# Cross-attention over context and latents, then a top-2 routed expert FFN

A Trainium2 kernel in raw Bass, and a series of changes to it. Each change is traced through the code, then its result is given.

The kernel is written engine by engine, with explicit semaphores, in two stages. `attention` runs bodies for `Batch(-2)` to `Batch(NB)`; each body overlaps the normalisation of one batch, the K, Q and V projections of another, the attention of a third and the output, norm and gate of a fourth, and many buffers have two halves chosen by batch parity. At the start the vector engine splits `wkv` and `wout`, staged inside `v_sb`, into high and low parts, so that the K, V and output projections each sum three partial products; `w_ready` tells the other engines when the split is over. `routed_ffn` ranks the tokens per expert into `TILES` = 35 tiles of 256 slots, gathers their rows with gpsimd, runs two matmul layers per tile and scatters the results into `y_rows`. The sync engine awaits both `y_stored` semaphores, then loads the rows back two batches at a time and stores `out`.

## The inputs

The reference program's inputs, by name, type and shape:

~~~text
x: float32 [32, 112, 256]
ctx_1024: float32 [32, 375, 256]
g_xattn: float32 [1]
g_ffn: float32 [1]
L0_xattn_ln_m_g: float32 [256]
L0_xattn_ln_m_b: float32 [256]
L0_xattn_ln_l_g: float32 [256]
L0_xattn_ln_l_b: float32 [256]
L0_xattn_Wq: float32 [256, 1024]
L0_xattn_Wkv: float32 [256, 2048]
L0_xattn_Wout: float32 [1024, 256]
L0_ffn_gate_w: float32 [256, 8]
L0_ffn_w1: float32 [8, 256, 1024]
L0_ffn_b1: float32 [8, 1024]
L0_ffn_w2: float32 [8, 1024, 256]
L0_ffn_b2: float32 [8, 256]
~~~

## The kernel

This version passes the check below. Parts that the changes do not touch are left out, as marked.

~~~python
import concourse.bass as bass
from concourse import mybir
from contextlib import ExitStack
F32 = mybir.dt.float32
F32R = mybir.dt.float32r
F16 = mybir.dt.float16
I32 = mybir.dt.int32
U32 = mybir.dt.uint32
ALU = mybir.AluOpType
ACT = mybir.ActivationFunctionType
AX = mybir.AxisListType
NB, LQ, LC, D = 32, 112, 375, 256
H, DH = 16, 64
LK = LC + LQ
LKP = LK + LK % 2
KD = D // 128
CT, CP = 3, LC // 3
NP = H // 2
KT = 4
INNER = H * DH
E, TOPK, F = 8, 2, 1024
EPS = 1e-5
ROWS = 256
TILES = (NB * LQ * TOPK + E * (ROWS - 1)) // ROWS
X_SCALE = 1024.0
UNITS = 20
class Batch:
    def __init__(self, at, i=None, step=0):
        self.at, self.i, self.step = at, i, step
    def __call__(self, per, extra=0):
        fixed = self.at * per + extra
        return fixed if self.i is None else self.i * (self.step * per) + fixed
    def has(self, offset):
        return self.i is not None or 0 <= self.at + offset < NB
    def halves(self, offset, per):
        fixed = per * ((self.at + offset) // 2 + 1)
        return fixed if self.i is None else self.i * (self.step // 2 * per) + fixed
    def parity(self, offset):
        return (self.at + offset) % 2
def batches(engine, body):
    for b in range(-2, 3):
        body(Batch(b))
    with engine.Fori(0, (NB - 6) // 2) as i:
        body(Batch(3, i, 2))
        body(Batch(4, i, 2))
    for b in range(NB - 3, NB + 1):
        body(Batch(b))
# ... lines 48 to 64 left out
def first_unit(b):
    if b.i is None and b.at == -2:
        return 0
    return b(UNITS, 2 + UNITS)
def before(b):
    return Batch(b.at - 1, b.i, b.step)
def lag_batch(b):
    return b.i is not None or b.at >= 1
def prev_pair(b, j):
    return b.has(0) if j >= 1 else lag_batch(b)
def pv_pair(b, j):
    return b.has(0) if j >= 2 else lag_batch(b)
def o_pair(b, j):
    return b.has(0) if j >= 3 else lag_batch(b)
def unit_number(b, kind, index):
    n = [u[:2] for u in units_of(b)].index((kind, index))
    return first_unit(b) + n + 1, (n + first_unit(Batch(0))) % 2
def attention(nc, x, ctx_in, g_x, ln_m_g, ln_m_b, ln_l_g, ln_l_b, wq, wkv, wout, gate_w, x2_out, xn_out, top_v, top_i, ident, w1, w2, peaks):
    with ExitStack() as st:
        sb = lambda name, shape, dt=F32: st.enter_context(nc.sbuf_tensor(name, shape, dt))
        sem = lambda name: st.enter_context(nc.semaphore(name))
        bank = lambda name: st.enter_context(nc.psum_tensor(name, [128, 512], F32))
# ... lines 87 to 145 left out
        out_done = sem("out_done"); x2_done = sem("x2_done"); stats2_done = sem("stats2_done"); rstd2_done = sem("rstd2_done")
        xn_done = sem("xn_done"); xnt_done = sem("xnt_done"); xnt_copied = sem("xnt_copied"); logits_done = sem("logits_done")
        logits_copied = sem("logits_copied"); top_done = sem("top_done"); stored = [sem("stored0"), sem("stored1")]
        block = st.enter_context(nc.Block())
        v_flat = v_sb[:, :, :, :].rearrange("p a b c -> p (a b c)")
        stage = v_flat[:, 0:KD * 2 * INNER].rearrange("p (k n) -> p k n", k=KD)
        stage_out = v_flat[:, KD * 2 * INNER:KD * 2 * INNER + NP * D].rearrange("p (j n) -> p j n", j=NP)
        @block.sync
        def _(sp):
            sp.dma_start(stage, wkv.rearrange("(k p) n -> p k n", p=128)).then_inc(w_loaded, 16)
            for n, a in enumerate((ln_m_g, ln_m_b, ln_l_g, ln_l_b)):
                sp.dma_start(affine[:, n, :], a.rearrange("(k p) -> p k", p=128), allow_slow_non_contiguous=True).then_inc(small_loaded, 16)
            sp.dma_start(tanh_g[:, :], g_x.partition_broadcast(128)).then_inc(small_loaded, 16)
            sp.dma_start(gate_sb[:, :, :], gate_w.rearrange("(k p) e -> p k e", p=128)).then_inc(small_loaded, 16)
            def load(b, off):
                s = b.parity(off)
                c = b(1, off)
                cx = ctx_in[c] if isinstance(c, int) else ctx_in[bass.ds(c, 1)].rearrange("o n d -> (o n) d")
                xx = x[c] if isinstance(c, int) else x[bass.ds(c, 1)].rearrange("o n d -> (o n) d")
                sp.dma_start(ctx_sb[0:CP, s], cx.rearrange("(t p) d -> p t d", p=CP)).then_inc(ctx_loaded[s], 16)
                sp.dma_start(x_sb[0:LQ, s], xx).then_inc(ctx_loaded[s], 16)
            load(Batch(0), 0)
            load(Batch(0), 1)
            sp.dma_start(wq_sb[:, :, :], wq.rearrange("(k p) n -> p k n", p=128)).then_inc(small_loaded, 16)
            sp.dma_start(stage_out, wout.rearrange("(j p) n -> p j n", p=128)).then_inc(small_loaded, 16)
            def body(b):
                if b.has(3) and not (b.i is None and b.at < -1):
                    sp.wait_ge(norm_done, b(1, 2))
                    load(b, 3)
                if b.has(0):
                    if lag_batch(b):
                        sp.wait_ge(peak_done, b(1))
                    for n, w in enumerate((w1, w2)):
                        rows = w.rearrange("e a b -> (e a) b")
                        each = rows.shape[0] // NB
                        part = rows[b.at * each:(b.at + 1) * each] if b.i is None else rows[bass.ds(b(each), each)]
                        part = part.rearrange("r (a n) -> (r a) n", n=512) if n == 0 else part.rearrange("(r a) n -> r (a n)", a=2)
                        sp.dma_start(w_part[:, n], part).then_inc(part_loaded, 16)
                    s = b.parity(0)
                    if b.at >= 2:
                        sp.wait_ge(x2_done, b(1, -1))
                    c = b(1)
                    xx = x[c] if isinstance(c, int) else x[bass.ds(c, 1)].rearrange("o n d -> (o n) d")
                    sp.dma_start(res_sb[0:LQ, s], xx).then_inc(res_loaded[s], 16)
                if b.has(-1) and not (b.i is None and b.at < 1):
                    s = b.parity(-1)
                    c = b(1, -1)
                    o1, o2 = (t[c] if isinstance(c, int) else t[bass.ds(c, 1)].rearrange("o n d -> (o n) d") for t in (x2_out, xn_out))
                    sp.wait_ge(x2_done, b(1))
                    sp.dma_start(o1, x2_sb[0:LQ, s]).then_inc(stored[s], 16)
                    sp.wait_ge(xn_done, b(1))
                    sp.dma_start(o2, xn_sb[0:LQ, s]).then_inc(stored[s], 16)
            batches(sp, body)
            for s in stored:
                sp.wait_ge(s, NB // 2 * 32)
        @block.gpsimd
        def _(pool):
# ... lines 203 to 205 left out
            pool.affine_select(out=ident[:, :], in_=ident[:, :], compare_op=ALU.not_equal, fill=1.0, base=0,
                               pattern=[[-1, 128]], channel_multiplier=1).then_inc(pool_step, 1)
            pool.memset(kv_f[:, :, LK:LKP], 0.0).then_inc(pool_step, 1)
            for s in range(2):
# ... lines 210 to 215 left out
            N = CT + 1
            r = lambda a, k=None: rstd[0:CP, a * N:(a + 1) * N] if k is None else rstd[0:LQ, a * N + CT:a * N + CT + 1]
            COUNT = 8
            def normalise(b, op, done):
                s = b.parity(2)
                rows_c = ctx_sb[0:CP, s] if op == ALU.subtract else norm_sb[0:CP, 0:CT]
                rows_l = x_sb[0:LQ, s] if op == ALU.subtract else norm_sb[0:LQ, CT]
                if op == ALU.subtract:
                    col_c, col_l = moments[0:CP, 0:CT, 0:1], moments[0:LQ, CT, 0:1]
                else:
                    col_c, col_l = rstd[0:CP, CT + 1:2 * CT + 1][:, :, None], rstd[0:LQ, 2 * CT + 1:2 * CT + 2]
                pool.tensor_tensor(norm_sb[0:CP, 0:CT], rows_c, col_c.broadcast_to((CP, CT, D)), op)
                pool.tensor_tensor(norm_sb[0:LQ, CT], rows_l, col_l.broadcast_to((LQ, D)), op).then_inc(done, 1)
            def body(b):
                step = lambda n: b(COUNT, 2 * COUNT + 10 + n)
                s = b.parity(2)
                for j in range(NP):
# ... lines 233 to 265 left out
                    if b.has(2) and j in (5, 7):
                        k = (j - 5) // 2
                        pool.wait_ge(kvhi_done, b(2, 4 + k + 1))
                        pool.tensor_tensor(kv_lo[:, s, k], kv_f[:, k], kv_hi[:, s, k].bitcast(F32), ALU.subtract).then_inc(kvlo_done, 1)
            batches(pool, body)
        @block.scalar
        def _(act):
            act.wait_ge(small_loaded, 16 * 8)
            act.activation(tanh_g[:, :], tanh_g[:, :], ACT.Tanh).then_inc(tanh_done, 1)
            def q_high(b, j):
                done, k = unit_number(b, "Q", j)
                act.wait_ge(proj_done, done)
                for r in range(2):
                    last = act.activation(q_hi[0:64, 8 * j + r:8 * j + 8:2], proj_ps[k][64 * r:64 * r + 64, 0:4 * LQ].rearrange("p (m q) -> p m q", m=4),
                                          ACT.Copy, scale=float(DH) ** -0.5)
                last.then_inc(kq_hi, 1)
            def q_again(tensor, j):
                act.activation(tensor[64:128, 8 * j:8 * j + 8], tensor[0:64, 8 * j:8 * j + 8].bitcast(F32), ACT.Copy).then_inc(q_copied, 1)
            def body(b):
                for j in range(NP):
# ... lines 286 to 306 left out
                    if prev_pair(b, j):
                        act.wait_ge(pt_done, b(H, 2 * j - 1))
                        act.activation(pt_sb[:, (j - 1) % 2, 0], pt_ps[0][:, 0:KT * LQ].rearrange("p (t q) -> p t q", t=KT), ACT.Copy).then_inc(pt_copied[0], 1)
                    if b.has(2) and j in (5, 7):
                        k = (j - 5) // 2
                        act.wait_ge(kv_affine, b(2, 4 + k + 1))
                        act.activation(kv_hi[:, b.parity(2), k], kv_f[:, k], ACT.Copy).then_inc(kvhi_done, 1)
                    if b.has(1):
                        done, k = unit_number(b, "V", j)
                        act.wait_ge(proj_done, done)
                        t, half_ = j % KT, j // KT
                        rows = 128 if t < KT - 1 else LKP - 128 * (KT - 1)
                        if b.i is None and b.at == -1 and j == 0:
                            act.wait_ge(w_ready, 2)
                        act.activation(v_sb[0:rows, b.parity(1), t, half_ * 512:half_ * 512 + 512], proj_ps[k][0:rows, :], ACT.Copy).then_inc(v_copied, 1)
                    if b.has(1) and j == 6:
                        act.wait_ge(kq_hi, b(10, 10 + 7))
                        q_again(q_hi, 0)
                    if b.has(1) and j == 7:
                        act.wait_ge(kq_lo, b(10, 10 + 7))
                        q_again(q_lo, 0)
                    if b.has(0) and j == 0:
                        act.wait_ge(kq_hi, b(10, 10))
                        q_again(q_hi, 1)
                    if b.has(0) and j == 1:
                        act.wait_ge(kq_lo, b(10, 10))
                        q_again(q_lo, 1)
            batches(act, body)
        @block.vector
        def _(dve):
            dve.wait_ge(w_loaded, 16)
            for k in range(KD):
                dve.tensor_copy(wkv_hi[:, k], stage[:, k]).then_inc(w_hi_done, 1)
            for k in range(KD):
                dve.wait_ge(w_hi_done, k + 1)
                dve.tensor_tensor(wkv_lo[:, k], stage[:, k], wkv_hi[:, k].bitcast(F32), ALU.subtract).then_inc(w_hi_done, 1)
            dve.wait_ge(small_loaded, 16 * 8)
            dve.tensor_copy(wout_hi[:, :, :], stage_out).then_inc(w_hi_done, 1)
            dve.wait_ge(w_hi_done, 5)
            dve.tensor_tensor(wout_lo[:, :, :], stage_out, wout_hi[:, :, :].bitcast(F32), ALU.subtract).then_inc(w_hi_done, 1)
            dve.wait_ge(w_hi_done, 6)
            for s in range(2):
                dve.memset(v_sb[96:128, s, KT - 1], 0.0).then_inc(w_ready, 1)
            dve.wait_ge(set_up, 1)
            dve.wait_ge(small_loaded, 16 * 8)
            dve.wait_ge(tanh_done, 1)
            def q_low(b, j):
                dve.wait_ge(kq_hi, b(10, 10 + (7 if j == 0 else 10)))
                k = unit_number(b, "Q", j)[1]
                for r in range(2):
                    last = dve.scalar_tensor_tensor(out=q_lo[0:64, 8 * j + r:8 * j + 8:2], in0=proj_ps[k][64 * r:64 * r + 64, 0:4 * LQ].rearrange("p (m q) -> p m q", m=4),
                                                    scalar=float(DH) ** -0.5, in1=q_hi[0:64, 8 * j + r:8 * j + 8:2].bitcast(F32), op0=ALU.mult, op1=ALU.subtract)
                last.then_inc(kq_lo, 1)
            def body(b):
                s = b.parity(2)
                sl = b.parity(-1)
                for j in range(NP):
                    if lag_batch(b) and j == 3:
                        dve.wait_ge(out_done, b(1))
                        dve.wait_ge(res_loaded[sl], b.halves(-1, 16))
                        if b.i is not None or b.at >= 3:
                            dve.wait_ge(stored[sl], b.halves(-3, 32))
                        dve.scalar_tensor_tensor(out=x2_sb[0:LQ, sl], in0=tail_ps[0:LQ, 0:D], scalar=tanh_g[0:LQ, 0:1], in1=res_sb[0:LQ, sl],
                                                 op0=ALU.mult, op1=ALU.add).then_inc(x2_done, 1)
                        dve.wait_ge(x2_done, b(1))
                        dve.bn_stats(stats2[0:LQ, :], x2_sb[0:LQ, sl]).then_inc(stats2_done, 1)
                    if lag_batch(b) and j == 7:
# ... lines 374 to 381 left out
                    if b.has(0):
                        for h in range(2):
                            dve.wait_ge(scores_done, b(H, 2 * j + h + 1))
                            dve.tensor_reduce(neg_max[0:LQ, j % 2, h:h + 1], scores_ps[h][0:LQ, 0:LK], AX.X, ALU.max, negate=True).then_inc(max_done, 1)
                    if b.has(2) and j == 1:
                        for t in range(CT + 1):
# ... lines 388 to 394 left out
                    if o_pair(b, j):
                        dve.wait_ge(o_high, b(NP, j - 2))
                        dve.tensor_tensor(o_lo[:, b.parity(0 if j >= 3 else -1), (j - 3) % NP], pv_ps[:, 0:LQ],
                                          o_hi[:, b.parity(0 if j >= 3 else -1), (j - 3) % NP].bitcast(F32), ALU.subtract).then_inc(o_copied, 1)
                    if b.has(0) and j == 0:
                        q_low(before(b), 1)
                    if b.has(1) and j == 6:
                        q_low(b, 0)
                    if b.has(2) and j in (5, 7):
# ... lines 404 to 409 left out
                        dve.tensor_scalar(kv_f[:, k, LC:LK], proj_ps[n][:, LC:LK], affine[:, 2, k:k + 1], affine[:, 3, k:k + 1], ALU.mult, ALU.add)
                        dve.tensor_scalar(lat_f[:, s, k], proj_ps[n][:, LC:LK], affine[:, 2, k:k + 1], affine[:, 3, k:k + 1], ALU.mult, ALU.add).then_inc(kv_affine, 1)
                    if lag_batch(b) and j == 7:
                        dve.wait_ge(top_done, b(2, -1))
# ... lines 414 to 420 left out
                    if prev_pair(b, j):
                        dve.wait_ge(pt_done, b(H, 2 * j))
                        dve.tensor_copy(pt_sb[:, (j - 1) % 2, 1], pt_ps[1][:, 0:KT * LQ].rearrange("p (t q) -> p t q", t=KT)).then_inc(pt_copied[1], 1)
                    if b.has(1):
                        idx = 10 + (j + 1 if j < 6 else j + 2)
# ... lines 426 to 437 left out
                    if b.has(0) and j == 2:
                        dve.wait_ge(part_loaded, b(32, 32))
                        c = b(1)
                        dve.tensor_reduce(peaks[:, c] if isinstance(c, int) else peaks[:, bass.ds(c, 1)].rearrange("p o w -> p (o w)"), w_part[:, :, :], AX.X, ALU.max, apply_absolute_value=True).then_inc(peak_done, 1)
                    if lag_batch(b) and j == 4:
                        dve.wait_ge(rstd2_done, b(2))
                        dve.tensor_scalar(xn_sb[0:LQ, sl], x2_sb[0:LQ, sl], moments2[0:LQ, 0:1], rstd2[0:LQ, 1:2], ALU.subtract, ALU.mult).then_inc(xn_done, 1)
                    if lag_batch(b) and j == 7:
                        c = b(1, -1)
# ... lines 447 to 451 left out
        def _(pe):
            pe.wait_ge(set_up, 1)
            def free(kind, idx):
                sem_ = {"K": kq_lo, "Q": kq_lo, "V": v_copied, "T": kv_affine}[kind]
                pe.wait_ge(sem_, idx)
            def body(b):
# ... lines 458 to 461 left out
                def take():
                    i = pos[0]
                    pos[0] += 1
                    back = i + len(earlier) - 2
                    if back >= 0:
                        free(seq[back][0], seq[back][2])
                    return proj_ps[i % 2]
                def three(out, lhs, rhs):
                    n = 0
                    for k in range(KD):
                        for a, c in ((0, 0), (0, 1), (1, 0)):
                            last = nc.tensor.matmul(out, lhs(a, k), rhs(c, k), start=(n == 0), stop=(n == 3 * KD - 1))
                            n += 1
                    return last
                for j in range(NP):
                    if b.has(0):
# ... lines 478 to 482 left out
                        for h in range(2):
                            if j or lag_batch(b):
                                pe.wait_ge(exp_done, b(H, 2 * j + h - 1))
                            for n, part in enumerate((q_hi, q_lo)):
                                last = nc.tensor.matmul(scores_ps[h][0:LQ, 0:LKP], part[:, 2 * j + h], k_both[:, 2 * j + h], start=(n == 0), stop=(n == 1))
                            last.then_inc(scores_done, 1)
                    if b.has(1):
                        s1 = b.parity(1)
                        if j == 0:
                            pe.wait_ge(kvlo_done, b(2, 4))
                            if b.i is None and b.at == -1:
                                pe.wait_ge(w_ready, 2)
                        ps = take()
                        three(ps[:, 0:LKP], lambda a, k: (wkv_hi, wkv_lo)[a][:, k, j * 128:j * 128 + 128],
                              lambda c, k: (kv_hi, kv_lo)[c][:, s1, k]).then_inc(proj_done, 1)
                    if prev_pair(b, j):
                        for h in range(2):
                            pe.wait_ge(p_ready, b(H, 2 * j - 1 + h))
                            if j >= 2 or lag_batch(b):
                                pe.wait_ge(pt_copied[h], b(NP, j - 1))
                            for t in range(KT):
                                last = nc.tensor.transpose(pt_ps[h][:, t * LQ:(t + 1) * LQ], p_sb[0:LQ, (j - 1) % 2, h, t * 128:(t + 1) * 128], ident[0:LQ, 0:LQ])
                            last.then_inc(pt_done, 1)
                    if b.has(1):
                        t, half_ = j % KT, j // KT
                        rows = 128 if t < KT - 1 else LKP - 128 * (KT - 1)
                        ps = take()
                        three(ps[0:rows, :], lambda a, k: (kv_hi, kv_lo)[a][:, s1, k, t * 128:t * 128 + rows],
                              lambda c, k: (wkv_hi, wkv_lo)[c][:, k, INNER + half_ * 512:INNER + half_ * 512 + 512]).then_inc(proj_done, 1)
                    if pv_pair(b, j):
                        p = (j - 2) % NP
# ... lines 514 to 518 left out
                        if j >= 3 or lag_batch(b):
                            pe.wait_ge(o_copied, b(NP, j - 2))
                        for t in range(KT):
                            for h in range(2):
                                n = 2 * p + h
                                last = nc.tensor.matmul(pv_ps[64 * h:64 * h + 64, 0:LQ], v_sb[:, sv, t, n * DH:(n + 1) * DH], pt_sb[:, (j - 2) % 2, h, t],
                                                        start=(t == 0), stop=(t == KT - 1))
                        last.then_inc(pv_done, 1)
                    if lag_batch(b):
                        sl = b.parity(-1)
                        if j == 2:
                            pe.wait_ge(o_copied, b(NP))
                            if b.i is not None or b.at >= 2:
                                pe.wait_ge(logits_copied, b(1, -1))
                            for p in range(NP):
                                for n, (oo, ww) in enumerate(((o_hi, wout_hi), (o_hi, wout_lo), (o_lo, wout_hi))):
                                    last = nc.tensor.matmul(tail_ps[0:LQ, 0:D], oo[:, sl, p], ww[:, p], start=(p == n == 0), stop=(p == NP - 1 and n == 2))
                            last.then_inc(out_done, 1)
                        if j == 5:
                            pe.wait_ge(xn_done, b(1))
                            for k in range(KD):
                                last = nc.tensor.transpose(tail_ps[:, k * LQ:(k + 1) * LQ], xn_sb[0:LQ, sl, k * 128:(k + 1) * 128], ident[0:LQ, 0:LQ])
                            last.then_inc(xnt_done, 1)
                        if j == 6:
                            pe.wait_ge(xnt_copied, b(1))
                            for k in range(KD):
                                last = nc.tensor.matmul(tail_ps[0:LQ, 256:256 + E], xnt_sb[:, k], gate_sb[:, k], start=(k == 0), stop=(k == KD - 1))
                            last.then_inc(logits_done, 1)
                    if b.has(2) and j in (4, 6):
# ... lines 548 to 562 left out
def routed_ffn(nc, g_x, w1, b1, w2, b2, x2_in, xn_in, out, y_rows, top_v, top_i, peaks):
    NTOK = NB * TOPK
    with ExitStack() as st:
        sb = lambda name, shape, dt=F32: st.enter_context(nc.sbuf_tensor(name, shape, dt))
        sem = lambda name: st.enter_context(nc.semaphore(name))
        bank = lambda name: st.enter_context(nc.psum_tensor(name, [128, 512], F32))
        KF = F // 128
# ... lines 570 to 574 left out
        N_HALF = 2 * TILES
# ... lines 576 to 581 left out
        GB, NG = 2, 4
        GROUPS = NB // GB
# ... lines 584 to 606 left out
        slot = sb("slot", [128, E, NB])
        picked = sb("picked", [128, TOPK, E, NB])
        token_f = picked[:, :, :, :].rearrange("p k e b -> p (k e b)")[:, 0:14 * TILES].rearrange("p (a s) -> p a s", a=7)
        slot_f = sb("slot_f", [128, TOPK, NB])
        slot_i = sb("slot_i", [128, TOPK, NB], I32)
        high_i = sb("high_i", [128, TOPK, NB], I32)
        high_f = sb("high_f", [128, TOPK, NB])
        low_f = sb("low_f", [128, TOPK, NB])
        columns = sb("columns", [128, 128])
        token_no = sb("token_no", [128, 2, NB // 2])
        token_i = sb("token_i", [128, 2 * TILES], I32)
        y_row_i = sb("y_row_i", [128, 2 * TILES], I32)
        spare_row = sb("spare_row", [128, 2 * TILES])
        top_f = sb("top_f", [128, TOPK, NB])
        count_f = sb("count_f", [128, E])
        count_i = sb("count_i", [128, 2, E], I32)
        tiles_f = sb("tiles_f", [128, E])
        tile_end = sb("tile_end", [128, E])
        slot_start = sb("slot_start", [128, E])
        ones = sb("ones", [128, 128])
        before_me = sb("before_me", [128, 128])
        tile_no = sb("tile_no", [1, TILES])
        tile_acc = sb("tile_acc", [1, 2, TILES])
        tile_expert = sb("tile_expert", [1, TILES], I32)
        weight = sb("weight", [128, TOPK, NB])
        ratio = sb("ratio", [128, 3, NB])
        tanh_f = sb("tanh_f", [128, 1])
# ... lines 634 to 652 left out
            def __init__(self, at, i=None):
                self.at, self.i = at, i
            def __call__(self, per, extra=0):
                fixed = self.at * per + extra
                return fixed if self.i is None else self.i * (2 * per) + fixed
            def halves(self, per, offset=0):
                fixed = per * ((self.at + offset) // 2 + 1)
                return fixed if self.i is None else self.i * per + fixed
            def has(self, offset):
                return self.i is not None or 0 <= self.at + offset < TILES
        def tiles(engine, body):
            for t in range(-2, 2):
                body(Tile(t))
            n = (TILES - 4) // 2
            with engine.Fori(0, n) as i:
                body(Tile(2, i))
                body(Tile(3, i))
            for t in range(2 + 2 * n, TILES):
                body(Tile(t))
        def row(tensor, c):
            return tensor[c] if isinstance(c, int) else tensor[bass.ds(c, 1)].rearrange("o p a d -> (o p) a d")
        UNIT_COUNT = 4 * E
        slots_of_stage = stage[:, :, :].rearrange("p s (h n) -> p (s h) n", h=2)
        def unit_source(u):
            e, n = u // 4, u % 2
            if u % 4 < 2:
                return w1[e, n * 128:(n + 1) * 128]
            return w2[e, n * F // 2:(n + 1) * F // 2].rearrange("(c p) d -> p c d", p=128)
        def staged(u):
            part = slots_of_stage[:, u % 4]
            return part if u % 4 < 2 else part.rearrange("p (c d) -> p c d", d=D)
        def split(u, a):
            e, n = u // 4, u % 2
            if u % 4 < 2:
                return (w1_hi, w1_lo)[a][:, n, e]
            return (w2_hi, w2_lo)[a][:, n * KF // 2:(n + 1) * KF // 2, e]
        def scale_of(u):
            kind = u % 4 // 2
            return scale[:, kind:kind + 1]
        def expert(engine, t, offset):
            at = bass.ds(t(1, offset), 1) if t.i is not None else slice(t.at + offset, t.at + offset + 1)
            return engine.value_load(tile_expert[0:1, at], min_val=0, max_val=E - 1)
        @block.sync
        def _(sp):
            sp.dma_start(tanh_f[:, :], g_x.partition_broadcast(128)).then_inc(tanh_loaded, 16)
            sp.dma_start(b1_rows[:, :], b1.rearrange("e (c p) -> (e c) p", p=128)).then_inc(b_loaded, 16)
            for u in range(UNIT_COUNT):
                if u >= 4:
                    sp.wait_ge(w_split, u - 3)
                sp.dma_start(staged(u), unit_source(u)).then_inc(weights_loaded[u % 4], 16)
            sp.dma_start(b2_sb[:, :, :], b2.partition_broadcast(128)).then_inc(b_loaded, 16)
            def load_x2(g):
                sp.dma_start(x2_sb[0:LQ, g % NG], x2_in[g * GB:(g + 1) * GB].rearrange("b p d -> p b d")).then_inc(x2_loaded[g % NG], 16)
            def store(g):
                sp.wait_ge(out_ready, (g + 1) * GB)
                sp.dma_start(out[g * GB:(g + 1) * GB].rearrange("b p d -> p b d"), o_sb[0:LQ, g % NG]).then_inc(out_stored[g % NG], 16)
            sp.wait_ge(tokens_counted, 1)
            for g in range(NG):
                load_x2(g)
            for s in range(2):
                sp.wait_ge(y_stored[s], (TILES + 1 - s) // 2 * 32)
            for g in range(GROUPS):
                if g >= NG:
                    sp.wait_ge(out_ready, (g - NG + 1) * GB)
                    load_x2(g)
                for k in range(TOPK):
                    sp.dma_start(y_in[0:LQ, g % NG, k], y_by_batch[:, k, g * GB:(g + 1) * GB]).then_inc(y_loaded[g % NG], 16)
                if g >= NG // 2:
                    store(g - NG // 2)
            for g in range(GROUPS - NG // 2, GROUPS):
                store(g)
            for s in range(NG):
                sp.wait_ge(out_stored[s], GROUPS // NG * 16)
        @block.gpsimd
        def _(pool):
            pool.memset(ones[:, :], 1.0).then_inc(made, 1)
            pool.memset(ident2[:, :], 0.0).then_inc(made, 1)
            pool.wait_ge(made, 2)
            pool.affine_select(out=before_me[:, :], in_=ones[:, :], compare_op=ALU.is_gt, fill=0.0, base=0,
                               pattern=[[1, 128]], channel_multiplier=-1).then_inc(made, 1)
            pool.affine_select(out=ident2[:, :], in_=ident2[:, :], compare_op=ALU.not_equal, fill=1.0, base=0,
                               pattern=[[-1, 128]], channel_multiplier=1).then_inc(made, 1)
            pool.iota(tile_no[:, :], pattern=[[1, TILES]], base=0, channel_multiplier=0,
                      allow_small_or_imprecise_dtypes=True).then_inc(made, 1)
            pool.iota(columns[:, :], pattern=[[1, 128]], base=0, channel_multiplier=0,
                      allow_small_or_imprecise_dtypes=True).then_inc(made, 1)
            pool.iota(token_no[:, :, :], pattern=[[0, 2], [LQ, NB // 2]], base=1, channel_multiplier=1,
                      allow_small_or_imprecise_dtypes=True).then_inc(made, 1)
            pool.iota(spare_row[:, :], pattern=[[128, 2 * TILES]], base=TOPK * NB * LQ + 1, channel_multiplier=1,
                      allow_small_or_imprecise_dtypes=True).then_inc(made, 1)
            pool.wait_ge(made, 8)
            for k in range(TOPK):
                pool.wait_ge(highs_hot, k + 1)
                pool.tensor_tensor(high_hot[0:LQ, k], high_hot[0:LQ, k], token_no[0:LQ, :, :].rearrange("p h b -> p (h b)")[:, :, None].broadcast_to((LQ, NB, N_HALF)),
                                   ALU.mult).then_inc(highs_ready, 1)
            pool.wait_ge(tokens_ready, 1)
            for t in range(-2, TILES + 2):
                if t + 2 < TILES:
                    if t >= 0:
                        pool.wait_ge(xt_done, t + 1)
                    for a in range(2):
                        n = 2 * (t + 2) + a
                        pool.indirect_dma_start(x_sb[:, t % 2, a], None, xn_rows, bass.IndirectOffsetOnAxis(ap=token_i[:, n:n + 1], axis=0)).then_inc(x_loaded[t % 2], 16)
                if t >= 2:
                    pool.wait_ge(y_ready, t - 1)
                    for a in range(2):
                        n = 2 * (t - 2) + a
                        pool.indirect_dma_start(y_rows, bass.IndirectOffsetOnAxis(ap=y_row_i[:, n:n + 1], axis=0), y_sb[:, t % 2, a], None).then_inc(y_stored[t % 2], 16)
        @block.scalar
        def _(act):
            act.wait_ge(tanh_loaded, 16)
            act.activation(tanh_f[:, :], tanh_f[:, :], ACT.Tanh).then_inc(act_done, 1)
            act.wait_ge(ratio_ready, 1)
            act.activation(ratio[0:LQ, 1], ratio[0:LQ, 0], ACT.Exp).then_inc(act_done, 1)
            act.wait_ge(scales_ready, 1)
            for u in range(UNIT_COUNT):
                act.wait_ge(weights_loaded[u % 4], (u // 4 + 1) * 16)
                act.activation(split(u, 0), staged(u), ACT.Copy, scale=scale_of(u)).then_inc(w_high, 1)
            def body(t):
                if t.has(1):
                    e1 = expert(act, t, 1)
                    for m in range(4):
                        act.wait_ge(h_done, t(4, 4 + m + 1))
                        if t.at >= 0 or m >= 2:
                            act.wait_ge(g_ready, t(4, 4 + m - 1))
                        for c in range(2):
                            last = act.activation(g_sb[:, m % 2, c], h_ps[m][:, c * ROWS:c * ROWS + ROWS], ACT.Gelu,
                                                  bias=b1_sb[:, bass.ds(e1, 1), m * 2 + c:m * 2 + c + 1].rearrange("p o c -> p (o c)"), scale=undo[:, 0:1])
                        last.then_inc(gelu_done, 1)
            tiles(act, body)
        @block.vector
        def _(dve):
            n_step = [0]
            def then(instruction):
                n_step[0] += 1
                instruction.then_inc(step, 1)
                dve.wait_ge(step, n_step[0])
            n_split = [0]
            def split_low(until):
                for u in range(n_split[0], until):
                    dve.wait_ge(w_high, u + 1)
                    dve.scalar_tensor_tensor(out=split(u, 1), in0=staged(u), scalar=scale_of(u), in1=split(u, 0), op0=ALU.mult, op1=ALU.subtract).then_inc(w_split, 1)
                n_split[0] = until
            L = slice(0, LQ)
# ... lines 797 to 857 left out
            for k in range(TOPK):
                dve.tensor_tensor(high_hot[L, k], columns[L, None, 0:N_HALF].broadcast_to((LQ, NB, N_HALF)),
                                  high_f[L, k, :, None].broadcast_to((LQ, NB, N_HALF)), ALU.is_equal).then_inc(highs_hot, 1)
            split_low(14)
            for k in range(TOPK):
                for b in range(0, NB, NB // 2):
                    dve.tensor_tensor(low_hot[L, k, b:b + NB // 2], columns[L, None, :].broadcast_to((LQ, NB // 2, 128)),
                                      low_f[L, k, b:b + NB // 2, None].broadcast_to((LQ, NB // 2, 128)), ALU.is_equal).then_inc(lows_ready, 1)
            split_low(20)
            for e in range(E - 1):
# ... lines 868 to 875 left out
            dve.wait_ge(tokens_counted, 1)
            n_ = lambda n: token_f[:, n]
            then(dve.tensor_copy(token_f[:, 0:4], small_ps[:, 0:4 * N_HALF].rearrange("p (n s) -> p n s", n=4)))
            dve.tensor_tensor(n_(4), n_(1), n_(3), ALU.add)
            dve.tensor_tensor(n_(5), n_(2), n_(3), ALU.add)
            then(dve.tensor_tensor(n_(6), n_(0), n_(1), ALU.add))
            dve.tensor_tensor(n_(2), n_(6), n_(5), ALU.add)
            dve.tensor_scalar(n_(0), n_(4), 0.0, float(NB // 2 * LQ), ALU.is_gt, ALU.mult)
            then(dve.tensor_scalar(n_(1), n_(5), 0.0, float(NB * LQ), ALU.is_gt, ALU.mult))
            dve.tensor_tensor(n_(3), n_(0), n_(2), ALU.add)
            then(dve.scalar_tensor_tensor(out=n_(4), in0=n_(2), scalar=0.0, in1=spare_row[:, :], op0=ALU.is_equal, op1=ALU.mult))
            dve.tensor_scalar(token_i[:, :], n_(3), -1.0, 0.0, ALU.add, ALU.max)
            dve.tensor_tensor(n_(5), n_(1), n_(4), ALU.add)
            then(dve.tensor_scalar(n_(6), n_(3), -1.0, None, ALU.add))
            then(dve.tensor_tensor(y_row_i[:, :], n_(5), n_(6), ALU.add))
            dve.sem_inc(tokens_ready, 1)
            split_low(UNIT_COUNT)
            dve.wait_ge(b_loaded, 32)
            def split_hidden(t, m):
                s = (t.at + 1) % 2
                dve.wait_ge(gelu_done, t(4, 4 + m + 1))
                if t.at >= 1:
                    dve.wait_ge(y_done, t(1))
                dve.tensor_scalar(g_hi[:, s, m], g_sb[:, m % 2], scale[:, 2:3], None, ALU.mult).then_inc(g_high, 1)
                dve.wait_ge(g_high, t(4, 4 + m + 1))
                dve.scalar_tensor_tensor(out=g_lo[:, s, m], in0=g_sb[:, m % 2], scalar=scale[:, 2:3], in1=g_hi[:, s, m], op0=ALU.mult, op1=ALU.subtract).then_inc(g_ready, 1)
            def body(t):
                if t.has(1):
                    for m in range(3):
                        split_hidden(t, m)
                if t.has(2):
# ... lines 907 to 912 left out
                    dve.wait_ge(xt_high, t(1, 3))
                    dve.scalar_tensor_tensor(out=xt_lo[:, s], in0=rows, scalar=X_SCALE, in1=xt_hi[:, s], op0=ALU.mult, op1=ALU.subtract).then_inc(xt_copied, 1)
                if t.has(1):
                    split_hidden(t, 3)
                if t.has(0):
# ... lines 918 to 921 left out
                    dve.scalar_tensor_tensor(out=y_sb[:, t.at % 2], in0=y_ps[t.at % 2][:, :].rearrange("p (a d) -> p a d", a=2), scalar=undo[:, 1:2],
                                             in1=b2_sb[:, bass.ds(e0, 1), :].broadcast_to((128, 2, D)), op0=ALU.mult, op1=ALU.add).then_inc(y_ready, 1)
            tiles(dve, body)
            for b in range(NB):
# ... lines 926 to 935 left out
        def _(pe):
# ... lines 937 to 940 left out
            pe.wait_ge(peaks_sem, 3)
            nc.tensor.matmul(small_ps[:, 384:387], ones[0:3, :], peak_diag[:, :], start=True, stop=True).then_inc(peaks_sem, 1)
            pe.wait_ge(counted, 1)
            rows = member[0:LQ, :, :].rearrange("p e b -> p (e b)")
            nc.tensor.matmul(small_ps[0:LQ, 0:E * NB], before_me[0:LQ, 0:LQ], rows, start=True, stop=True)
            nc.tensor.matmul(small_ps[0:LQ, E * NB:2 * E * NB], ones[0:LQ, 0:LQ], rows, start=True, stop=True).then_inc(counted, 1)
            for k in range(TOPK):
                for h in range(2):
# ... lines 949 to 957 left out
            PARTS = ((0, 0), (0, 1), (1, 0))
            def body(t):
# ... lines 960 to 981 left out
                if t.has(0):
                    e0 = expert(pe, t, 0)
                    s = t.at % 2
                    if t.at >= 2:
                        pe.wait_ge(y_ready, t(1, -1))
                    for r in range(2):
                        for m in range(4):
                            if r == 0:
                                pe.wait_ge(g_ready, t(4, m + 1))
                            for c in range(2):
                                for n, (a, b) in enumerate(PARTS):
                                    last = nc.tensor.matmul(y_ps[s][:, r * D:r * D + D], (g_hi, g_lo)[a][:, s, m, c, r * 128:r * 128 + 128],
                                                            (w2_hi, w2_lo)[b][:, m * 2 + c, bass.ds(e0, 1), :].rearrange("p o d -> p (o d)"),
                                                            start=(m == c == n == 0), stop=(m == 3 and c == 1 and n == 2))
                    last.then_inc(y_done, 1)
            tiles(pe, body)
def program(nc, x, ctx, g_x, g_f, ln_m_g, ln_m_b, ln_l_g, ln_l_b, wq, wkv, wout, gate_w, w1, b1, w2, b2, out):
    dram = lambda name, shape: nc.dram_tensor(name, shape, F32).ap()
    x2_dram = dram("x2_dram", [NB, LQ, D])
    xn_dram = dram("xn_dram", [NB, LQ, D])
    y_rows = dram("y_rows", [TOPK * NB * LQ + TILES * ROWS, D])
    with ExitStack() as st:
        top_v = st.enter_context(nc.sbuf_tensor("top_v", [128, NB, TOPK], F32))
        top_i = st.enter_context(nc.sbuf_tensor("top_i", [128, NB, TOPK], U32))
        peaks = st.enter_context(nc.sbuf_tensor("peaks", [128, NB, 2], F32))
        with ExitStack() as inner:
            ident = inner.enter_context(nc.sbuf_tensor("ident", [128, 128], F32))
            attention(nc, x, ctx, g_x, ln_m_g, ln_m_b, ln_l_g, ln_l_b, wq, wkv, wout, gate_w, x2_dram, xn_dram, top_v, top_i, ident, w1, w2, peaks)
        routed_ffn(nc, g_f, w1, b1, w2, b2, x2_dram, xn_dram, out, y_rows, top_v, top_i, peaks)
_INS = ['x', 'ctx_1024', 'g_xattn', 'g_ffn', 'L0_xattn_ln_m_g', 'L0_xattn_ln_m_b', 'L0_xattn_ln_l_g', 'L0_xattn_ln_l_b',
        'L0_xattn_Wq', 'L0_xattn_Wkv', 'L0_xattn_Wout', 'L0_ffn_gate_w', 'L0_ffn_w1', 'L0_ffn_b1', 'L0_ffn_w2', 'L0_ffn_b2']
_OUTS = [((NB, LQ, D), 'float32')]
def kernel(**inputs):
# ... lines 1015 to 1020 left out
    for name in _INS:
        a = _np.ascontiguousarray(inputs[name])
        arrays[f"in_{name}_dram"] = a
        args.append(nc.dram_tensor(f"in_{name}_dram", a.shape, _mybir.dt.from_np(a.dtype), kind="ExternalInput").ap())
    for i, (shape, dtype) in enumerate(_OUTS):
        dt = _mybir.dt.from_np(_np.dtype(dtype))
        args.append(nc.dram_tensor(f"out_{i}_dram", shape, dt, kind="ExternalOutput").ap())
# ... lines 1028 to 1032 left out
~~~

## The check

Each version is built for the chip and then run in the instruction-level simulator with its race detector on. The run must end, and the outputs must be finite and agree with the reference within bounds. A version can fail by a data race (a PSUM bank conflict among them), a semaphore race, a deadlock, NaN or inf, wrong values, a read of memory that it has not written, or a refusal by the build. The simulator fills memory that was never written with NaN and refuses most reads of bytes that still belong to an earlier tile.

## Change 1, to the kernel above

~~~diff
--- before.py
+++ after.py
@@ -316,8 +316,8 @@
                         act.wait_ge(proj_done, done)
                         t, half_ = j % KT, j // KT
                         rows = 128 if t < KT - 1 else LKP - 128 * (KT - 1)
-                        if b.i is None and b.at == -1 and j == 0:
-                            act.wait_ge(w_ready, 2)
+                        if b.i is None and b.at in (-1, 0) and j == 0:
+                            act.wait_ge(w_ready, b.at + 2)
                         act.activation(v_sb[0:rows, b.parity(1), t, half_ * 512:half_ * 512 + 512], proj_ps[k][0:rows, :], ACT.Copy).then_inc(v_copied, 1)
                     if b.has(1) and j == 6:
                         act.wait_ge(kq_hi, b(10, 10 + 7))
~~~

The scalar engine's single wait for `w_ready` of 2 before its first `v_sb` write becomes a wait for 1 in batch -1 and for 2 in batch 0. Two things are to be checked: whether `w_ready` of 1 covers every earlier access to the half of `v_sb` written in batch -1, and whether the first write to the other half follows the wait for 2.

`stage` takes `KD * 2 * INNER` = 4096 columns of `v_flat`, which is the first half of `v_sb`; `stage_out` takes the next 2048, in the second half. Six split instructions read these areas and raise `w_hi_done`, and `dve.wait_ge(w_hi_done, 6)` stands before both memsets. The memset of half 0 is issued first. VectorE's queue is strict FIFO by the Trainium skill's PSUM page, so `w_ready` of 1 is that memset's count. In batch -1 `b.parity(1)` is 0, so the V copies there touch half 0 only, after its staged weights were read and its rows 96 to 127 cleared.

In batch 0 `b.parity(1)` is 1. There `b.at + 2` is 2, and with `j == 0` the wait stands directly before the first V copy of the batch. Batch -2 copies no V, since `b.has(1)` is false. The first V copy into half 1 therefore follows the second memset, and the reads of `stage_out` before it.

Verdict: it passes the check.

Result: the version passed the check.

## Change 2, to the kernel above

~~~diff
--- before.py
+++ after.py
@@ -616,7 +616,7 @@
         token_no = sb("token_no", [128, 2, NB // 2])
         token_i = sb("token_i", [128, 2 * TILES], I32)
         y_row_i = sb("y_row_i", [128, 2 * TILES], I32)
-        spare_row = sb("spare_row", [128, 2 * TILES])
+        spare_row = sb("spare_row", [128, 1])
         top_f = sb("top_f", [128, TOPK, NB])
         count_f = sb("count_f", [128, E])
         count_i = sb("count_i", [128, 2, E], I32)
@@ -738,7 +738,7 @@
                       allow_small_or_imprecise_dtypes=True).then_inc(made, 1)
             pool.iota(token_no[:, :, :], pattern=[[0, 2], [LQ, NB // 2]], base=1, channel_multiplier=1,
                       allow_small_or_imprecise_dtypes=True).then_inc(made, 1)
-            pool.iota(spare_row[:, :], pattern=[[128, 2 * TILES]], base=TOPK * NB * LQ + 1, channel_multiplier=1,
+            pool.iota(spare_row[:, :], pattern=[[0, 1]], base=TOPK * NB * LQ + 1, channel_multiplier=1,
                       allow_small_or_imprecise_dtypes=True).then_inc(made, 1)
             pool.wait_ge(made, 8)
             for k in range(TOPK):
@@ -746,7 +746,7 @@
                 pool.tensor_tensor(high_hot[0:LQ, k], high_hot[0:LQ, k], token_no[0:LQ, :, :].rearrange("p h b -> p (h b)")[:, :, None].broadcast_to((LQ, NB, N_HALF)),
                                    ALU.mult).then_inc(highs_ready, 1)
             pool.wait_ge(tokens_ready, 1)
-            for t in range(-2, TILES + 2):
+            for t in range(-2, TILES):
                 if t + 2 < TILES:
                     if t >= 0:
                         pool.wait_ge(xt_done, t + 1)
@@ -883,7 +883,7 @@
             dve.tensor_scalar(n_(0), n_(4), 0.0, float(NB // 2 * LQ), ALU.is_gt, ALU.mult)
             then(dve.tensor_scalar(n_(1), n_(5), 0.0, float(NB * LQ), ALU.is_gt, ALU.mult))
             dve.tensor_tensor(n_(3), n_(0), n_(2), ALU.add)
-            then(dve.scalar_tensor_tensor(out=n_(4), in0=n_(2), scalar=0.0, in1=spare_row[:, :], op0=ALU.is_equal, op1=ALU.mult))
+            then(dve.tensor_scalar(n_(4), n_(2), 0.0, spare_row[:, :], ALU.is_equal, ALU.mult))
             dve.tensor_scalar(token_i[:, :], n_(3), -1.0, 0.0, ALU.add, ALU.max)
             dve.tensor_tensor(n_(5), n_(1), n_(4), ALU.add)
             then(dve.tensor_scalar(n_(6), n_(3), -1.0, None, ALU.add))
@@ -999,7 +999,7 @@
     dram = lambda name, shape: nc.dram_tensor(name, shape, F32).ap()
     x2_dram = dram("x2_dram", [NB, LQ, D])
     xn_dram = dram("xn_dram", [NB, LQ, D])
-    y_rows = dram("y_rows", [TOPK * NB * LQ + TILES * ROWS, D])
+    y_rows = dram("y_rows", [TOPK * NB * LQ + 128, D])
     with ExitStack() as st:
         top_v = st.enter_context(nc.sbuf_tensor("top_v", [128, NB, TOPK], F32))
         top_i = st.enter_context(nc.sbuf_tensor("top_i", [128, NB, TOPK], U32))
~~~

The change shrinks `spare_row` to one column and the spare part of `y_rows` to 128 rows, and ends the gpsimd loop at `TILES`. Two things are to be checked: whether the scatters issued bring `y_stored` to the counts that sync awaits, and whether scatters of different tiles that name the same spare rows of `y_rows` are free of a race.

`TILES` is 35, and the loop now runs `t` from -2 to 34. The scatter still takes tile `t - 2`, so tiles 0 to 32 are scattered: 17 even ones give `y_stored[0]` 17 × 32 = 544. Sync awaits `(TILES + 1 - s) // 2 * 32` = 576 there, so it would park for good. That shows only once the loop has ended; another fault is met inside it.

An empty slot has `n_(2)` = 0, so its row is `spare_row` minus 1, now 7168 plus the partition for every slot. There are 35 × 256 - 7168 = 1792 empty slots. If an expert's last tile holds 1 to 127 tokens, its halves share empty partitions. If none does, at most 8 × 128 lie in experts' tiles, and at least three whole tiles are empty, at least one of them scattered.

Such a tile's two scatters name one row, with no wait between them in `for a in range(2)`. The Trainium skill's DMA page lets only a completion semaphore order two DMAs' writes. The writes race. Rows from 7168 up hold no token's result, so this overlap breaks the detector's rule without touching a token's result.

Verdict: it fails with a data race.

Result: the version failed with a data race.

~~~text
RaceCondition: Single-core race (core 0)
WRITE(y_rows) without proper synchronization with prior op WRITE(y_rows) that updates y_stored1 to 112, but this WRITE only waited on y_stored1 >= 96. Both are SDMA packets (numbered per (queue, engine) ring, over the whole run, in the order their producers registered them): prior is packet #38 on SWDGE queue 0 (qPoolDynamic) engine 8; current is packet #39 on SWDGE queue 0 (qPoolDynamic) engine 8: same ring (engine 8), but no packet from #38 up to (not including) #39 carries DMB or WB, and a bit on the later packet itself orders nothing before it. Remedy: DMB or WB on the earlier packet (or o [cut]
[cut]
~~~

## Change 3, to the kernel above

~~~diff
--- before.py
+++ after.py
@@ -491,7 +491,7 @@
                         if j == 0:
                             pe.wait_ge(kvlo_done, b(2, 4))
                             if b.i is None and b.at == -1:
-                                pe.wait_ge(w_ready, 2)
+                                pe.wait_ge(w_ready, 1)
                         ps = take()
                         three(ps[:, 0:LKP], lambda a, k: (wkv_hi, wkv_lo)[a][:, k, j * 128:j * 128 + 128],
                               lambda c, k: (kv_hi, kv_lo)[c][:, s1, k]).then_inc(proj_done, 1)
~~~

The tensor engine's wait in batch -1 before its first K projection asks for `w_ready` of 1 instead of 2. Two things are to be checked: whether `w_ready` of 1 implies that `wkv_hi`, `wkv_lo`, `wout_hi` and `wout_lo` are complete, and whether the memset of the second half of `v_sb` is still ordered before the tensor engine's reads of it.

The vector engine raises `w_hi_done` six times: twice for `wkv_hi`, twice for `wkv_lo`, once for `wout_hi` and once for `wout_lo`. `dve.wait_ge(w_hi_done, 6)` stands before both memsets that raise `w_ready`, and 6 needs all six completions. So `w_ready` of 1, whichever memset gives it, means that all four weight buffers are complete when the first K projection reads `wkv_hi` and `wkv_lo`.

The tensor engine reads `v_sb` in the matmuls under `if pv_pair(b, j):`, first in batch 0 at `j` = 2. In that same pass `prev_pair(b, j)` holds, and `pe.wait_ge(pt_copied[h], b(NP, j - 1))` has asked for `pt_copied[0]` of 1. The scalar engine issues that copy in batch 0, after its stream passed `act.wait_ge(w_ready, 2)` in batch -1. A count of 2 needs both memsets. Every tensor engine read of `v_sb`, in either half, is thus ordered after the second memset through the scalar engine.

Verdict: it passes the check.

Result: the version passed the check.

## Change 4, to the kernel above

~~~diff
--- before.py
+++ after.py
@@ -746,17 +746,17 @@
                 pool.tensor_tensor(high_hot[0:LQ, k], high_hot[0:LQ, k], token_no[0:LQ, :, :].rearrange("p h b -> p (h b)")[:, :, None].broadcast_to((LQ, NB, N_HALF)),
                                    ALU.mult).then_inc(highs_ready, 1)
             pool.wait_ge(tokens_ready, 1)
-            for t in range(-2, TILES + 2):
+            for t in range(-2, TILES):
                 if t + 2 < TILES:
                     if t >= 0:
                         pool.wait_ge(xt_done, t + 1)
                     for a in range(2):
                         n = 2 * (t + 2) + a
                         pool.indirect_dma_start(x_sb[:, t % 2, a], None, xn_rows, bass.IndirectOffsetOnAxis(ap=token_i[:, n:n + 1], axis=0)).then_inc(x_loaded[t % 2], 16)
-                if t >= 2:
-                    pool.wait_ge(y_ready, t - 1)
+                if t >= 0:
+                    pool.wait_ge(y_ready, t + 1)
                     for a in range(2):
-                        n = 2 * (t - 2) + a
+                        n = 2 * t + a
                         pool.indirect_dma_start(y_rows, bass.IndirectOffsetOnAxis(ap=y_row_i[:, n:n + 1], axis=0), y_sb[:, t % 2, a], None).then_inc(y_stored[t % 2], 16)
         @block.scalar
         def _(act):
~~~

The gpsimd loop now ends at `TILES` and scatters tile `t`, rather than tile `t - 2`, after issuing the gather for tile `t + 2`. Two things are to be checked: whether `y_ready` can reach `t + 1` with only the gathers issued by then, and whether every tile's scatter is still issued, so that `y_stored` reaches the counts awaited.

Pass `t` first issues the gather of tile `t + 2` and then waits for `y_ready` of `t + 1`. The vector engine raises `y_ready` once per tile, under `t.has(0)` in `body(t)`. Ahead of it that body handles tile `t + 1` under `t.has(1)` and tile `t + 2` under `t.has(2)`, where `dve.wait_ge(xt_high, t(1, 3))` asks for a count of `t + 3`. Tile `t + 2` is the furthest one needed, and its gather is already issued. That gather waits for `xt_done` of `t + 1`, which concerns tile `t`, gathered two passes before. No printed wait points at a later pass, so `y_ready` reaches `t + 1`.

Scatters are issued for `t` from 0 to 34, and `n = 2 * t + a` names each of the 70 columns of `y_row_i` once. The 18 even tiles give 18 × 32 = 576 and the 17 odd ones 17 × 32 = 544, which are the values of `(TILES + 1 - s) // 2 * 32`. Slot `t % 2` of `y_sb` is the one that the vector engine filled for tile `t`.

Verdict: it passes the check.

Result: the version passed the check.

## Change 5, to the kernel above

~~~diff
--- before.py
+++ after.py
@@ -746,7 +746,7 @@
                 pool.tensor_tensor(high_hot[0:LQ, k], high_hot[0:LQ, k], token_no[0:LQ, :, :].rearrange("p h b -> p (h b)")[:, :, None].broadcast_to((LQ, NB, N_HALF)),
                                    ALU.mult).then_inc(highs_ready, 1)
             pool.wait_ge(tokens_ready, 1)
-            for t in range(-2, TILES + 2):
+            for t in range(-2, TILES):
                 if t + 2 < TILES:
                     if t >= 0:
                         pool.wait_ge(xt_done, t + 1)
~~~

The change ends the gpsimd gather-and-scatter loop at `TILES` instead of `TILES + 2` and leaves its body as it was. Two things are to be checked: whether the scatters issued bring both `y_stored` semaphores to the counts that sync awaits, and whether every row of `y_rows` loaded into `y_in` has been written.

`TILES` is (7168 + 2040) // 256 = 35, so the loop now runs `t` from -2 to 34. Its body scatters tile `t - 2` once `t >= 2`, so tiles 0 to 32 are scattered and tiles 33 and 34 are not. Each tile adds 2 × 16 to `y_stored[t % 2]`. The 17 even tiles give 544 and the 16 odd ones 512. Sync asks `(TILES + 1 - s) // 2 * 32`: 576 for `s` = 0 and 544 for `s` = 1. Each semaphore is short by one tile.

Sync meets `s` = 0 first, holding 544 against 576. Only the gpsimd scatters add to `y_stored`, and gpsimd has left its loop, so the count stays. The loads into `y_in` and the stores to `out` stand behind this wait in the same stream.

Columns 66 to 69 of `y_row_i` go unused as well, so a token routed to the last two tiles would have an unwritten row in `y_rows`. No load ever reads it, because sync never passes the wait. The run cannot end.

Verdict: it deadlocks.

Result: the version deadlocked.

~~~text
DeadlockException: Deadlock detected!
simulate(): machine quiescent with 5 timeline(s) still parked — deadlock:
  The program has branches, so an instruction said to be still to come may never run.
  Core 0: SP is stuck at I-7234 (EventSemaphore, just before kernel.py:719): y_stored0 (Sem180) is 544 and must be >= 576. Everything found on this core that adds to it has run; PL I-7819 (DMACopy, kernel.py:760) is the last in program order.
  Core 0: ACT is stuck at I-11571 (EventSemaphore, just after kernel.py:779): barrier_Pool_Activation_PE_DVE_SP_release (Sem97) is 0 and must be >= 1. PL I-11580 (EventSemaphore) would add 4, but comes 1 instruction after I-11579, where PL is stuck.
[cut]
~~~

## Change 6, on top of change 1

~~~diff
--- before.py
+++ after.py
@@ -152,11 +152,6 @@
         stage_out = v_flat[:, KD * 2 * INNER:KD * 2 * INNER + NP * D].rearrange("p (j n) -> p j n", j=NP)
         @block.sync
         def _(sp):
-            sp.dma_start(stage, wkv.rearrange("(k p) n -> p k n", p=128)).then_inc(w_loaded, 16)
-            for n, a in enumerate((ln_m_g, ln_m_b, ln_l_g, ln_l_b)):
-                sp.dma_start(affine[:, n, :], a.rearrange("(k p) -> p k", p=128), allow_slow_non_contiguous=True).then_inc(small_loaded, 16)
-            sp.dma_start(tanh_g[:, :], g_x.partition_broadcast(128)).then_inc(small_loaded, 16)
-            sp.dma_start(gate_sb[:, :, :], gate_w.rearrange("(k p) e -> p k e", p=128)).then_inc(small_loaded, 16)
             def load(b, off):
                 s = b.parity(off)
                 c = b(1, off)
@@ -165,6 +160,12 @@
                 sp.dma_start(ctx_sb[0:CP, s], cx.rearrange("(t p) d -> p t d", p=CP)).then_inc(ctx_loaded[s], 16)
                 sp.dma_start(x_sb[0:LQ, s], xx).then_inc(ctx_loaded[s], 16)
             load(Batch(0), 0)
+            for k in range(KD):
+                sp.dma_start(stage[:, k], wkv[k * 128:(k + 1) * 128]).then_inc(w_loaded, 16)
+            for n, a in enumerate((ln_m_g, ln_m_b, ln_l_g, ln_l_b)):
+                sp.dma_start(affine[:, n, :], a.rearrange("(k p) -> p k", p=128), allow_slow_non_contiguous=True).then_inc(small_loaded, 16)
+            sp.dma_start(tanh_g[:, :], g_x.partition_broadcast(128)).then_inc(small_loaded, 16)
+            sp.dma_start(gate_sb[:, :, :], gate_w.rearrange("(k p) e -> p k e", p=128)).then_inc(small_loaded, 16)
             load(Batch(0), 1)
             sp.dma_start(wq_sb[:, :, :], wq.rearrange("(k p) n -> p k n", p=128)).then_inc(small_loaded, 16)
             sp.dma_start(stage_out, wout.rearrange("(j p) n -> p j n", p=128)).then_inc(small_loaded, 16)
@@ -334,22 +335,22 @@
             batches(act, body)
         @block.vector
         def _(dve):
-            dve.wait_ge(w_loaded, 16)
-            for k in range(KD):
-                dve.tensor_copy(wkv_hi[:, k], stage[:, k]).then_inc(w_hi_done, 1)
-            for k in range(KD):
-                dve.wait_ge(w_hi_done, k + 1)
-                dve.tensor_tensor(wkv_lo[:, k], stage[:, k], wkv_hi[:, k].bitcast(F32), ALU.subtract).then_inc(w_hi_done, 1)
-            dve.wait_ge(small_loaded, 16 * 8)
-            dve.tensor_copy(wout_hi[:, :, :], stage_out).then_inc(w_hi_done, 1)
-            dve.wait_ge(w_hi_done, 5)
-            dve.tensor_tensor(wout_lo[:, :, :], stage_out, wout_hi[:, :, :].bitcast(F32), ALU.subtract).then_inc(w_hi_done, 1)
-            dve.wait_ge(w_hi_done, 6)
-            for s in range(2):
-                dve.memset(v_sb[96:128, s, KT - 1], 0.0).then_inc(w_ready, 1)
             dve.wait_ge(set_up, 1)
-            dve.wait_ge(small_loaded, 16 * 8)
-            dve.wait_ge(tanh_done, 1)
+            def split_wkv():
+                for k in range(KD):
+                    dve.wait_ge(w_loaded, 32)
+                    dve.tensor_copy(wkv_hi[:, k], stage[:, k]).then_inc(w_hi_done, 1)
+                for k in range(KD):
+                    dve.wait_ge(w_hi_done, k + 1)
+                    dve.tensor_tensor(wkv_lo[:, k], stage[:, k], wkv_hi[:, k].bitcast(F32), ALU.subtract).then_inc(w_hi_done, 1)
+                dve.wait_ge(w_hi_done, 4)
+                dve.memset(v_sb[96:128, 0, KT - 1], 0.0).then_inc(w_ready, 1)
+            def split_wout():
+                dve.tensor_copy(wout_hi[:, :, :], stage_out).then_inc(w_hi_done, 1)
+                dve.wait_ge(w_hi_done, 5)
+                dve.tensor_tensor(wout_lo[:, :, :], stage_out, wout_hi[:, :, :].bitcast(F32), ALU.subtract).then_inc(w_hi_done, 1)
+                dve.wait_ge(w_hi_done, 6)
+                dve.memset(v_sb[96:128, 1, KT - 1], 0.0).then_inc(w_ready, 1)
             def q_low(b, j):
                 dve.wait_ge(kq_hi, b(10, 10 + (7 if j == 0 else 10)))
                 k = unit_number(b, "Q", j)[1]
@@ -361,6 +362,12 @@
                 s = b.parity(2)
                 sl = b.parity(-1)
                 for j in range(NP):
+                    if b.i is None and b.at == -2 and j == 2:
+                        split_wkv()
+                        dve.wait_ge(small_loaded, 16 * 8)
+                    if b.i is None and b.at == -1 and j == 6:
+                        split_wout()
+                        dve.wait_ge(tanh_done, 1)
                     if lag_batch(b) and j == 3:
                         dve.wait_ge(out_done, b(1))
                         dve.wait_ge(res_loaded[sl], b.halves(-1, 16))
@@ -491,7 +498,7 @@
                         if j == 0:
                             pe.wait_ge(kvlo_done, b(2, 4))
                             if b.i is None and b.at == -1:
-                                pe.wait_ge(w_ready, 2)
+                                pe.wait_ge(w_ready, 1)
                         ps = take()
                         three(ps[:, 0:LKP], lambda a, k: (wkv_hi, wkv_lo)[a][:, k, j * 128:j * 128 + 128],
                               lambda c, k: (kv_hi, kv_lo)[c][:, s1, k]).then_inc(proj_done, 1)
@@ -527,6 +534,8 @@
                     if lag_batch(b):
                         sl = b.parity(-1)
                         if j == 2:
+                            if b.i is None and b.at == 1:
+                                pe.wait_ge(w_ready, 2)
                             pe.wait_ge(o_copied, b(NP))
                             if b.i is not None or b.at >= 2:
                                 pe.wait_ge(logits_copied, b(1, -1))
~~~

The change loads batch 0 first, splits the `wkv` load in two, moves the weight splits into the vector engine's batch bodies, and adjusts the `w_ready` waits. Two things are to be checked: whether `stage` and `stage_out` are fully read before `v_sb` is overwritten, and whether every reader of `affine`, `wq_sb` and the split weights is ordered after their load or split.

`stage` is columns 0 to 4095 of `v_flat`, the first half of `v_sb`; `stage_out` is 4096 to 6143, in the second. `split_wkv` awaits `w_loaded` of 32, both loads, and `w_hi_done` of 4, all its reads of `stage`, before it clears half 0. `split_wout` awaits 6 before it clears half 1. VectorE is strict FIFO by the Trainium skill's PSUM page, so `w_ready` counts half 0, then half 1. The scalar engine awaits 1 before writing half 0 in batch -1 and 2 before half 1 in batch 0.

`dve.wait_ge(small_loaded, 16 * 8)` stands at `j` = 2 of batch -2, before the `affine` reads at `j` = 5 and before `split_wout`. Q projections start in batch -1, after the tensor engine's wait for `kvlo_done` of 2. That count follows `kvhi_done`, raised by the scalar engine after its own wait for all eight small loads, `wq_sb` included. The tensor engine reads the `wkv` parts after `w_ready` of 1 and the `wout` parts after 2.

Verdict: it passes the check.

Result: the version passed the check.

## Change 7, on top of change 6

~~~diff
--- before.py
+++ after.py
@@ -534,8 +534,6 @@
                     if lag_batch(b):
                         sl = b.parity(-1)
                         if j == 2:
-                            if b.i is None and b.at == 1:
-                                pe.wait_ge(w_ready, 2)
                             pe.wait_ge(o_copied, b(NP))
                             if b.i is not None or b.at >= 2:
                                 pe.wait_ge(logits_copied, b(1, -1))
~~~

The change removes the tensor engine's wait for `w_ready` of 2 before the output projection of batch 1. Two things are to be checked: whether the wait on `o_copied` there implies that `wout_hi` and `wout_lo` are complete, and whether the tensor engine's reads of the second half of `v_sb` are ordered after its memset by other waits.

In batch 1 `pe.wait_ge(o_copied, b(NP))` asks for 8. The vector engine raises `o_copied` under `o_pair(b, j)`: five times in batch 0, for `j` = 3 to 7, and three times in batch 1, for `j` = 0 to 2. All of these are issued after `split_wout()`, which stands in batch -1 at `j == 6` of the same stream and ends behind `dve.wait_ge(w_hi_done, 6)`. The fifth and sixth counts are the completions of `wout_hi` and `wout_lo`. So `o_copied` of 8 implies that both are complete before the output projection reads them.

The second half of `v_sb` holds the V rows of batch 1. The scalar engine writes them in batch 0, where it first passes `act.wait_ge(w_ready, 2)` at `j` = 0. The tensor engine's first `pv_ps` matmuls for that batch come at `j` = 2 of batch 1, after `pe.wait_ge(pt_copied[h], b(NP, j - 1))` asked for 9. The scalar engine issues the ninth copy counted by `pt_copied[0]` after its own wait. The memset thus precedes these reads.

Verdict: it passes the check.

Result: the version passed the check.
